# A change to a kernel

A Trainium2 kernel in raw Bass. Each change is traced through the code before it is run; then its result is given, and at the end why.

## The inputs

From the reference program:

~~~python
kernel_name = 'mk_dlrm_tower_d1_rec_r8_d1d704'
~~~

The reference program's inputs, by name, type and shape:

~~~text
dense_ctx: float32 [1024, 16]
ids: int32 [1024, 39]
tbl_0: float32 [1250, 16]
tbl_1: float32 [12500, 16]
tbl_2: float32 [1250, 16]
tbl_3: float32 [12500, 16]
tbl_4: float32 [12500, 16]
tbl_5: float32 [12500, 16]
tbl_6: float32 [125000, 16]
tbl_7: float32 [1000, 16]
tbl_8: float32 [1250, 16]
tbl_9: float32 [12500, 16]
tbl_10: float32 [1000, 16]
tbl_11: float32 [1000, 16]
tbl_12: float32 [125000, 16]
tbl_13: float32 [1250, 16]
tbl_14: float32 [12500, 16]
tbl_15: float32 [125000, 16]
tbl_16: float32 [12500, 16]
tbl_17: float32 [1250, 16]
tbl_18: float32 [12500, 16]
tbl_19: float32 [1000, 16]
tbl_20: float32 [12500, 16]
tbl_21: float32 [1250, 16]
tbl_22: float32 [125000, 16]
tbl_23: float32 [1000, 16]
tbl_24: float32 [1250, 16]
tbl_25: float32 [125000, 16]
tbl_26: float32 [1250, 16]
tbl_27: float32 [12500, 16]
tbl_28: float32 [12500, 16]
tbl_29: float32 [125000, 16]
tbl_30: float32 [12500, 16]
tbl_31: float32 [12500, 16]
tbl_32: float32 [12500, 16]
tbl_33: float32 [1000, 16]
tbl_34: float32 [1250, 16]
tbl_35: float32 [1000, 16]
tbl_36: float32 [1250, 16]
tbl_37: float32 [1250, 16]
tbl_38: float32 [12500, 16]
W_top1: float32 [272, 512]
b_top1: float32 [512]
W_top2: float32 [512, 256]
b_top2: float32 [256]
W_top3: float32 [256, 1]
L0_rec_W1: float32 [128, 39, 39]
L0_rec_b1: float32 [128]
L0_rec_W2: float32 [128, 128, 39]
L0_rec_b2: float32 [128]
~~~

## The kernel

This version passes the check below. Parts that the changes do not touch are left out, as marked.

~~~python
import itertools
from contextlib import ExitStack
import numpy as np
import concourse.bass as bass
from concourse import mybir
from concourse.alu_op_type import AluOpType as ALU
ACT = mybir.ActivationFunctionType
F32 = mybir.dt.float32
F32R = mybir.dt.float32r
I32 = mybir.dt.int32
P = 128
B, M, D = 1024, 39, 16
S = 128
CTX = 16
CTX_ROWS = (0, 32, 64)
CTX_K = CTX_ROWS[-1] + CTX
F1, F2 = 512, 256
BT = 32
Q = P // BT
DT = D // Q
N = DT * P
TILES = B // BT
PAIRS = 2 * TILES
LOOKUPS = -(-M // Q)
LOOKED = 8
HELD = 4
SOON = 6
SHIFTS = (M + 1) // 2
ZP = 15
K1 = P
C1 = -(-(SHIFTS * M - ZP) // K1)
SPLIT = (0, 1, 2, 3, 4, 5)
ZH, ZW, ZL = 2 * M, 96, 112
ONE_H, ONE_L = ZH + ZP, ZW + ZP
MB = 4
MA = 12
MD = M - MA
D_BANKS = -(-MD // MB)
A_BANKS = -(-MA // MB)
D_LAST = 5
ORDER = "DADDDADDAD"
EARLY = 1
LATE = 7
SLOTS = len(ORDER)
TILE_SLOTS = 2 * SLOTS
RING = 3
assert ORDER.count("D") == D_BANKS and ORDER.count("A") == A_BANKS
BK_ACC1, BK_T = 6, 7
STT_PER_PAIR = 2 * MD + 2
ACT_PER_PAIR = 2 * MA
ADDS_PER_PAIR = A_BANKS + 3
LAST_ADDS = 4
LOOKUPS_FIRST, LOOKUPS_NEXT = 3 * LOOKUPS, 5
FIRST_TILES = 2
WARM = 7
GROUPS = ((0, 512), (512, 960), (960, 1024))
def fields(kind, j):
    if kind == "D":
        return range(MB * j, min(MB * j + MB, MD))
    if kind == "L":
        return range(MB * (D_LAST + j), min(MB * (D_LAST + j) + MB, MD))
    return range(MD + MB * j, min(MD + MB * j + MB, M))
def columns(kind, j):
    return slice(fields(kind, j).start * S, fields(kind, j).stop * S)
def d_banks(p):
    return D_LAST if p == PAIRS - 1 else D_BANKS
# ... lines 67 to 72 left out
        for kind in ORDER:
# ... lines 74 to 82 left out
BANK_SLOTS = bank_order()
BANKS = [bank for banks in BANK_SLOTS for bank in banks]
NTH = {bank: n for n, bank in enumerate(BANKS)}
LAST_BANKS = [2 * (n % RING) + sub for n in range(len(BANKS) - 3, len(BANKS)) for sub in range(2)]
TAIL_1, TAIL_2, TAIL_3 = (BK_ACC1, *LAST_BANKS[0:3]), LAST_BANKS[3:5], LAST_BANKS[5]
def stt_count(p, j):
    return p * STT_PER_PAIR + 2 * sum(len(fields("D", k)) for k in range(j + 1)) + 2 * (j == d_banks(p) - 1)
def act_count(p, j):
    return p * ACT_PER_PAIR + 2 * sum(len(fields("A", k)) for k in range(j + 1))
def last_count(j):
    return PAIRS * ACT_PER_PAIR + 2 * sum(len(fields("L", k)) for k in range(j + 1))
def layer1_steps(p, s):
    slot = SLOTS * p + s
    if 2 * slot <= C1:
        return [(1, v) for v in (2 * slot, 2 * slot + 1) if v <= C1]
    for t in range(2, TILES):
        at = TILE_SLOTS * (t - 2)
        first, apart = (15, 1) if t == 2 else (at + 11, 2) if t < SOON else (at + 6, 3)
        v, rest = divmod(slot - first, apart)
        if rest == 0 and 0 <= v <= C1:
            return [(t, v)]
    return []
def is_split(t, v):
    return t >= SOON and v in SPLIT
def splits(t, v):
    return sum(is_split(u, w) for u in range(t + 1) for w in range(C1) if (u, w) <= (t, v))
def split_after(p, j):
    slots = [s for s, kind in enumerate(ORDER) if kind == "D"] + [SLOTS]
    return [at for s in range(slots[j], slots[j + 1]) for at in layer1_steps(p, s) if is_split(*at)]
PUT_DVE, PUT_ACT = (0, 1), (2, 3)
def split_pair(t):
    return 2 * t - 4 if t < SOON else 2 * t - 5
SPLIT_IN = {split_pair(t): t for t in range(2, TILES)}
def turn_step(p, s):
    t = SPLIT_IN.get(p - 1)
    return t if t is not None and s == (3 if t == 2 else 0 if t < SOON else 4) else None
CALM = 4
def lookups(p):
    return 6 if p == 0 or p >= 4 else 5
def high_slots(p):
    return (6, 7) if p == 0 else (4, 5) if p == 2 else (1, 4) if SPLIT_IN[p] < SOON else (3, 6)
CONTEXT_AT, CONTEXT_LOW = (14, 9), (16, 18)
def sums_step(p, s):
    return p // 2 - 1 if p % 2 == 0 and p and s == 5 else None
MLP_AT = {}
for g, tile, at in ((0, 17, (0, 8, 11, 14, 20, 28, 34)), (1, 30, (8, 11, 14, 17, 20, 23, 27))):
    for s, step in zip(at, [(1, c) for c in range(F1 // P)] + [(2, c) for c in range(F2 // P)] + [(3, 0)]):
        MLP_AT[TILE_SLOTS * tile + s] = (g, *step)
def mlp_step(p, s):
    return MLP_AT.get(SLOTS * p + s)
# ... lines 133 to 136 left out
            uses += [("expand", t, v) for t, v in layer1_steps(p, s) if v < C1]
# ... lines 138 to 145 left out
STAGED = staging_uses()
STAGING = list(STAGED)
MLP_STEPS = [use[1:] for use in STAGING if use[0] == "mlp"]
def cin_tower(nc, table, ids_first, ids, first_row, w1a, w1b, fold, w2, b2, sel, ident, rows_sum, wt1, wt1c, bt1, wt2, bt2, wt3, ctx_t, out):
    with ExitStack() as stack:
        def sb(name, shape, dt=F32):
            return stack.enter_context(nc.sbuf_tensor(name, shape, dt))
        def sem(name):
            return stack.enter_context(nc.semaphore(name))
        ps = stack.enter_context(nc.psum_tensor("ps", [P, 8, N], F32))
# ... lines 156 to 162 left out
        x0t = sb("x0t", [P, 2, N], F32R)
        sel_st = sb("sel_st", [2 * M, C1, K1])
        sel_r = sb("sel_r", [2 * M, C1, K1], F32R)
        ident_sb = sb("ident_sb", [P, P])
        rows_sum_sb = sb("rows_sum_sb", [P, BT])
        w1_sb = sb("w1_sb", [K1, C1 + 1, S])
        w1b_sb = sb("w1b_sb", [K1, C1 + 1, S])
        wz = sb("wz", [P, S], F32R)
        w1h = sb("w1h", [K1, C1, S], F32R)
        w1l = sb("w1l", [K1, C1, S], F32R)
# ... lines 173 to 180 left out
        x1 = sb("x1", [S, 2, N])
        x1h = sb("x1h", [S, 2, N], F32R)
        x1l = sb("x1l", [S, 2, N], F32R)
        fy = sb("fy", [P, 2, 2, MA, S])
# ... lines 185 to 223 left out
        s_w2h = sem("s_w2h")
# ... lines 225 to 228 left out
        s_full = sem("s_full")
        s_x0t = sem("s_x0t")
        s_rep0 = sem("s_rep0")
        s_ones = sem("s_ones")
        s_prod = sem("s_prod")
        s_prod_first = sem("s_prod_first")
        s_wzh = sem("s_wzh")
        s_wz = sem("s_wz")
        s_w1h = sem("s_w1h")
        s_w1l = sem("s_w1l")
        s_z1 = sem("s_z1")
        s_sq = sem("s_sq")
        s_zl = sem("s_zl")
        s_late = sem("s_late")
        s_mm1 = sem("s_mm1")
        s_x1h = sem("s_x1h")
        s_x1 = sem("s_x1")
        s_x1l = sem("s_x1l")
        s_y_first = sem("s_y_first")
        s_y = sem("s_y")
# ... lines 249 to 251 left out
        s_p1 = sem("s_p1")
        s_p2t = sem("s_p2t")
        s_hid = sem("s_hid")
        s_tail_mm = sem("s_tail_mm")
        s_tail = sem("s_tail")
        s_out = sem("s_out")
        constants = ((ident_sb[:], ident), (b2_sb[:], b2), (rows_sum_sb[:], rows_sum))
        mlp_weights = ((wt1_sb[:], wt1), (wt1c_sb[:], wt1c), (wt2_sb[:], wt2), (wt3_sb[:], wt3), (bt1_sb[:], bt1),
                       (bt2_sb[:], bt2), (ctx_sb[:], ctx_t))
        def emb(p, sub, m):
            return e[:, p // 2, m, 2 * (p % 2) + sub:2 * (p % 2) + sub + 1]
        def put_in_place(t, k, q):
            return (e[q * BT:(q + 1) * BT, t, k:M:Q, :],
                    looked[k * BT:(k + 1) * BT, t % LOOKED, 0:len(range(k, M, Q)), q * DT:(q + 1) * DT])
        def wait_put(engine, t):
            if t < FIRST_TILES:
                engine.wait_ge(s_put_act, Q * len(PUT_ACT) * (t + 1))
                engine.wait_ge(s_put_dve, Q * len(PUT_DVE) * (t + 1))
            else:
                engine.wait_ge(s_put[t - FIRST_TILES], 16 * Q * Q)
        def multiplied_out(engine, t):
            wait_put(engine, t)
            if t >= LOOKED:
                engine.wait_ge(s_eh, 3 * (t - LOOKED + 1))
            x = [e[:, t, m:m + ZP, :].rearrange("p m d -> p (m d)") for m in (0, SHIFTS - 1)]
            engine.tensor_tensor(prod[:, t % LOOKED, :], *x, ALU.mult).then_inc(s_prod_first if t < FIRST_TILES else s_prod, 1)
        def low_parts(engine, t):
            done, hl = s_el_first if t < FIRST_TILES else s_el, e_hl[:, t % HELD, :, :].rearrange("p m d -> p (m d)")
            engine.wait_ge(s_eh, 3 * t + 1)
            engine.tensor_tensor(hl[:, M * DT:2 * M * DT], e[:, t, :, :].rearrange("p m d -> p (m d)"), hl[:, 0:M * DT],
                                 ALU.subtract).then_inc(done, 1)
            engine.wait_ge(s_eh, 3 * t + 2)
            engine.tensor_tensor(hl[:, ZL * DT:(ZL + ZP) * DT], prod[:, t % LOOKED, :], hl[:, ZH * DT:(ZH + ZP) * DT],
                                 ALU.subtract).then_inc(done, 1)
        def y_bank(n, sub, width):
            return ps[:, 2 * (n % RING) + sub, 0:width]
        def drained(n, sub=1):
            kind, p, j = BANKS[n]
            if kind == "D":
                return s_stt, stt_count(p, j) - (1 - sub)
            count = last_count(j) if kind == "L" else act_count(p, j)
            return s_fy, count - (1 - sub) * len(fields(kind, j))
        P1_OPS = 4
        with nc.Block() as block:
# ... lines 296 to 319 left out
            def _(pool):
                def look_up(n):
                    t, j = divmod(n, LOOKUPS)
                    if j == 0 and t >= LOOKED:
                        wait_put(pool, t - LOOKED)
                    nc.gpsimd.indirect_dma_start(
                        looked[:, t % LOOKED, j, :], None, table, bass.IndirectOffsetOnAxis(rows[:, t, j:j + 1], 0)
                    ).then_inc(s_look[t], 16)
                def added(p, k, j, out, a, b):
                    pool.wait_ge(s_fy, act_count(p, j))
                    if k:
                        pool.wait_ge(s_fsum, ADDS_PER_PAIR * p + k)
                    nc.gpsimd.tensor_tensor(out, a, b, ALU.add).then_inc(s_fsum, 1)
                def first_fields(p):
                    f = fy[:, p % 2, :, 0, :]
                    added(p, 0, 0, f, f, b2_sb[:].rearrange("p (o s) -> p o s", o=1).to_broadcast([P, 2, S]))
                def middle_fields(p):
                    added(p, 1, 1, fy[:, p % 2, :, 0:4, :], fy[:, p % 2, :, 0:4, :], fy[:, p % 2, :, 4:8, :])
                def four_to_two(p, k, j, m):
                    added(p, k, j, fy[:, p % 2, :, m:m + 2, :], fy[:, p % 2, :, m:m + 2, :], fy[:, p % 2, :, m + 2:m + 4, :])
                def last_two(p):
                    added(p, 4, 2, fy[:, p % 2, :, 0:2, :], fy[:, p % 2, :, 0:2, :], fy[:, p % 2, :, 8:10, :])
                def whole_sum(p):
                    if p >= LATE + 2:
                        pool.wait_ge(s_stt, stt_count(p - 2, 0))
                    elif p >= 2:
                        pool.wait_ge(s_late, 2 * (p - 1))
                    added(p, 5, 2, fsum[:, p % 2, :, :], fy[:, p % 2, :, 0, :], fy[:, p % 2, :, 1, :])
                def last_sum():
                    p, h, n = PAIRS - 1, (PAIRS - 2) % 2, ADDS_PER_PAIR * PAIRS
                    pool.wait_ge(s_fy, last_count(0))
                    pool.wait_ge(s_fsum, n)
                    nc.gpsimd.tensor_tensor(fy[:, h, :, 0:2, :], fy[:, h, :, 0:2, :], fy[:, h, :, 2:4, :], ALU.add).then_inc(s_fsum, 1)
                    pool.wait_ge(s_fy, last_count(1))
                    pool.wait_ge(s_fsum, n + 1)
                    nc.gpsimd.tensor_tensor(fy[:, h, :, 0:2, :], fy[:, h, :, 0:2, :], fy[:, h, :, 4:6, :], ALU.add).then_inc(s_fsum, 1)
                    pool.wait_ge(s_fsum, n + 2)
                    nc.gpsimd.tensor_tensor(fy[:, h, :, 0, :], fy[:, h, :, 0, :], fy[:, h, :, 6, :], ALU.add).then_inc(s_fsum, 1)
                    pool.wait_ge(s_stt, stt_count(p - 1, 0))
                    pool.wait_ge(s_fsum, n + 3)
                    nc.gpsimd.tensor_tensor(fsum[:, h, :, :], fy[:, h, :, 0, :], fy[:, h, :, 1, :], ALU.add).then_inc(s_fsum, 1)
                def position_sum(t):
                    pool.wait_ge(s_x1, t + 1)
                    src, n = x1[:, t % 2, :], P1_OPS * t
                    for half, dst in ((2 * P, xs[:]), (P, xt[:]), (2 * BT, xu[:]), (BT, p1[:, t * BT:(t + 1) * BT])):
                        if n:
                            pool.wait_ge(s_p1, n)
                        nc.gpsimd.tensor_tensor(dst, src[:, 0:half], src[:, half:2 * half], ALU.add).then_inc(s_p1, 1)
                        src, n = dst, n + 1
                pool.wait_ge(s_rows, 1)
                for n in range(FIRST_TILES * LOOKUPS):
                    look_up(n)
                pool.wait_ge(s_rows, 2)
                for n in range(FIRST_TILES * LOOKUPS, LOOKUPS_FIRST):
                    look_up(n)
                pool.wait_ge(s_const, 16 * len(constants))
                first_fields(0)
                middle_fields(0)
# ... lines 378 to 391 left out
                    def look_ahead(count):
                        for k in itertools.islice(ahead, count):
                            look_up(k)
# ... lines 395 to 429 left out
            def _(act):
                def scaled_fields(p, j):
                    nth = NTH["A", p, j]
                    if j == 0 and p >= 2:
                        act.wait_ge(s_fsum, ADDS_PER_PAIR * (p - 1))
                    for sub in range(2):
                        act.wait_ge(s_y if sub else s_y_first, nth + 1)
                        for k, m in enumerate(fields("A", j)):
                            nc.scalar.activation(fy[:, p % 2, sub, m - MD, :], ps[:, 2 * (nth % RING) + sub, k * S:(k + 1) * S],
                                                 ACT.Copy, scale=emb(p, sub, m)).then_inc(s_fy, 1)
                def last_scaled_fields(j):
                    p = PAIRS - 1
                    nth = NTH["L", p, j]
                    act.wait_ge(s_fsum, ADDS_PER_PAIR * p)
                    for sub in range(2):
                        act.wait_ge(s_y if sub else s_y_first, nth + 1)
                        for k, m in enumerate(fields("L", j)):
                            nc.scalar.activation(fy[:, (p - 1) % 2, sub, m - MB * D_LAST, :],
                                                 ps[:, 2 * (nth % RING) + sub, k * S:(k + 1) * S],
                                                 ACT.Copy, scale=emb(p, sub, m)).then_inc(s_fy, 1)
                def turned(t):
                    act.wait_ge(s_full, STAGED["turn", t] + 1)
                    if t >= 2:
                        act.wait_ge(s_mm1, C1 * (t - 1))
                    nc.scalar.activation(x0t[:, t % 2, :], ps[:, BK_T, :], ACT.Copy).then_inc(s_x0t, 1)
                def square(t, v):
                    k = C1 * t + v
                    if t == 0:
                        act.wait_ge(s_rep0, v + 1)
                        src = ps[:, v, :]
                    else:
                        act.wait_ge(s_full, STAGED["expand", t, v] + 1)
                        src = ps[:, BK_T, :]
                    if k >= 2:
                        act.wait_ge(s_mm1, k - 1)
                    if is_split(t, v):
                        nc.scalar.activation(zh[:, k % 2, :], src, ACT.Square).then_inc(s_z1, 1)
                        nc.scalar.activation(src, src, ACT.Square).then_inc(s_sq, 1)
                    else:
                        nc.scalar.activation(z1[:, k % 2, :], src, ACT.Square).then_inc(s_z1, 1)
                def first_layer(t):
                    act.wait_ge(s_mm1, C1 * (t + 1))
                    if t >= 2:
                        act.wait_ge(s_y, NTH["D", 2 * (t - 2) + 1, D_BANKS - 1] + 1)
                    nc.scalar.activation(x1h[:, t % 2, :], ps[:, BK_ACC1, :], ACT.Relu).then_inc(s_x1h, 1)
                    if t >= 2:
                        act.wait_ge(s_p1, P1_OPS * (t - 1))
                    nc.scalar.activation(x1[:, t % 2, :], ps[:, BK_ACC1, :], ACT.Relu, scale=0.5).then_inc(s_x1, 1)
                def put(t):
                    act.wait_ge(s_look[t], 16 * LOOKUPS)
                    for k in PUT_ACT:
                        for q in range(Q):
                            nc.scalar.activation(*put_in_place(t, k, q), ACT.Copy).then_inc(s_put_act, 1)
                def high_part(t):
                    wait_put(act, t)
                    if t >= HELD:
                        act.wait_ge(s_full, STAGED["turn", t - HELD] + 1)
                    nc.scalar.activation(e_hl[:, t % HELD, 0:M, :].bitcast(F32R), e[:, t, :, :], ACT.Copy).then_inc(s_eh, 1)
                def products_high(t):
                    if t == 0:
                        act.wait_ge(s_ones, 1)
                    if t < FIRST_TILES:
                        act.wait_ge(s_prod_first, t + 1)
                    else:
                        act.wait_ge(s_prod, t - FIRST_TILES + 1)
                    src = prod[:, t % LOOKED, :].rearrange("p (m d) -> p m d", d=DT)
                    for row in (ZH, ZW):
                        nc.scalar.activation(e_hl[:, t % HELD, row:row + ZP, :].bitcast(F32R), src, ACT.Copy).then_inc(s_eh, 1)
                def context_high():
                    act.wait_ge(s_mlpw, 16 * len(mlp_weights))
                    nc.scalar.activation(ctx_r[:], ctx_sb[:], ACT.Copy).then_inc(s_ctxh, 1)
                    nc.scalar.activation(wt1c_r[:], wt1c_sb[:], ACT.Copy).then_inc(s_ctxh, 1)
                def sums_turned(t):
                    act.wait_ge(s_full, STAGED["sums", t] + 1)
                    nc.scalar.activation(p2t[:, t * BT:(t + 1) * BT], ps[:, BK_T, 0:BT], ACT.Copy).then_inc(s_p2t, 1)
                def mlp(g, layer, c):
                    lo, hi = GROUPS[g]
                    n = hi - lo
                    act.wait_ge(s_full, STAGED["mlp", g, layer, c] + 1)
                    if layer == 1:
                        nc.scalar.activation(hid1[:, c, 0:n], ps[:, BK_T, 0:n], ACT.Relu,
                                             bias=bt1_sb[:, c:c + 1]).then_inc(s_hid, 1)
                    elif layer == 2:
                        nc.scalar.activation(hid2[:, c, 0:n], ps[:, BK_T, 0:n], ACT.Relu,
                                             bias=bt2_sb[:, c:c + 1]).then_inc(s_hid, 1)
                    else:
                        nc.scalar.activation(y_sb[:, lo:hi], ps[0:1, BK_T, 0:n], ACT.Copy).then_inc(s_hid, 1)
                act.wait_ge(s_sel, 16)
                nc.scalar.activation(sel_r[:], sel_st[:], ACT.Copy).then_inc(s_selr, 1)
                act.wait_ge(s_fold, 1)
                nc.scalar.activation(w1_sb[0:M, 0, :], ps[0:M, BK_ACC1, 0:S], ACT.Copy).then_inc(s_w1ok, 1)
                nc.scalar.activation(wz[:], w1_sb[:, C1, :], ACT.Copy, scale=2.0).then_inc(s_wzh, 1)
                act.wait_ge(s_w2a, 16)
                nc.scalar.activation(w2h[:, MD * S:], w2_st[:, MD * S:], ACT.Copy, scale=0.5).then_inc(s_w2h, 1)
                act.wait_ge(s_w1ok, 1)
                nc.scalar.activation(w1h[:], w1_sb[:, 0:C1, :], ACT.Copy).then_inc(s_w1h, 1)
                put(0)
                high_part(0)
                products_high(0)
                turned(0)
                for v in range(C1):
                    square(0, v)
                first_layer(0)
                put(1)
                high_part(1)
                for n, (kind, p, j) in enumerate(BANK_SLOTS[0]):
                    if kind == "A":
                        scaled_fields(p, j)
                    if n == 0:
                        products_high(1)
                    if n == 3:
                        turned(1)
                for p in range(PAIRS):
                    mine = SPLIT_IN.get(p)
                    for s in range(SLOTS):
                        for at in layer1_steps(p, s):
                            if at[1] < C1:
                                square(*at)
                            else:
# ... lines 549 to 569 left out
                for c in range(F1 // P):
                    act.wait_ge(s_tail_mm, c + 1)
                    nc.scalar.activation(hid1[:, c, 0:n], ps[:, TAIL_1[c], 0:n], ACT.Relu, bias=bt1_sb[:, c:c + 1]).then_inc(s_tail, 1)
                for c in range(F2 // P):
                    act.wait_ge(s_tail_mm, F1 // P + c + 1)
                    nc.scalar.activation(hid2[:, c, 0:n], ps[:, TAIL_2[c], 0:n], ACT.Relu,
                                         bias=bt2_sb[:, c:c + 1]).then_inc(s_tail, 1)
                act.wait_ge(s_tail_mm, F1 // P + F2 // P + 1)
                nc.scalar.activation(y_sb[:, lo:hi], ps[0:1, TAIL_3, 0:n], ACT.Copy).then_inc(s_tail, 1)
            @block.vector
            def _(dve):
                def put(t):
                    dve.wait_ge(s_look[t], 16 * LOOKUPS)
                    for k in PUT_DVE:
                        for q in range(Q):
                            nc.vector.tensor_copy(*put_in_place(t, k, q)).then_inc(s_put_dve, 1)
                def w2_low(cols):
                    nc.vector.scalar_tensor_tensor(w2l[:, cols], w2_st[:, cols], 0.5, w2h[:, cols], ALU.mult,
                                                   ALU.subtract).then_inc(s_w2l, 1)
                def square_low(t, v):
                    k = C1 * t + v
                    dve.wait_ge(s_sq, splits(t, v))
                    if k >= 2:
                        dve.wait_ge(s_mm1, k - 1)
                    nc.vector.tensor_tensor(zl[:, k % 2, :], ps[:, BK_T, :], zh[:, k % 2, :], ALU.subtract).then_inc(s_zl, 1)
                def context_low():
                    rows = slice(CTX_ROWS[1], CTX_ROWS[1] + CTX)
                    dve.wait_ge(s_ctxh, 1)
                    nc.vector.tensor_tensor(ctx_r[rows, :], ctx_sb[rows, :], ctx_r[rows, :], ALU.subtract).then_inc(s_ctxl, 1)
                def context_weights_low():
                    rows = slice(CTX_ROWS[2], CTX_ROWS[2] + CTX)
                    dve.wait_ge(s_ctxh, 2)
                    nc.vector.tensor_tensor(wt1c_r[rows, :], wt1c_sb[rows, :], wt1c_r[rows, :], ALU.subtract).then_inc(s_ctxl, 1)
                def first_layer_low(t):
                    dve.wait_ge(s_x1, t + 1)
                    nc.vector.scalar_tensor_tensor(x1l[:, t % 2, :], ps[:, BK_ACC1, :], 0.0, x1h[:, t % 2, :], ALU.max,
                                                   ALU.subtract).then_inc(s_x1l, 1)
                dve.wait_ge(s_ids, 2 * 16)
                row = first_row_sb[:].rearrange("p (o x) -> p o x", o=1)
                nc.vector.tensor_tensor(rows[:, 0:FIRST_TILES, :], ids_sb[:, 0:FIRST_TILES, :],
                                        row.to_broadcast([P, FIRST_TILES, LOOKUPS]), ALU.add).then_inc(s_rows, 1)
                nc.vector.memset(e_hl[:, :, ZH:P, :], 1.0).then_inc(s_ones, 1)
                dve.wait_ge(s_w1, 3 * 16)
                nc.vector.tensor_tensor(w1_sb[:], w1_sb[:], w1b_sb[:], ALU.add).then_inc(s_w1sum, 1)
                dve.wait_ge(s_ids_all, 16)
                nc.vector.tensor_tensor(rows[:, FIRST_TILES:TILES, :], ids_sb[:, FIRST_TILES:TILES, :],
                                        row.to_broadcast([P, TILES - FIRST_TILES, LOOKUPS]), ALU.add).then_inc(s_rows, 1)
                dve.wait_ge(s_wzh, 1)
                nc.vector.scalar_tensor_tensor(wz[ZW:ZL, :], w1_sb[ZW:ZL, C1, :], 2.0, wz[ZW:ZL, :], ALU.mult,
                                               ALU.subtract).then_inc(s_wz, 1)
                put(0)
                multiplied_out(nc.vector, 0)
                low_parts(nc.vector, 0)
                dve.wait_ge(s_w2h, 1)
                for j in range(A_BANKS):
                    w2_low(columns("A", j))
                dve.wait_ge(s_w2d, 16)
                for j in range(D_BANKS + 1):
                    if j < D_BANKS:
                        cols = columns("D", j)
                        nc.vector.tensor_scalar(w2h[:, cols], w2_st[:, cols], 0.5, None, ALU.mult).then_inc(s_w2h, 1)
                    if j:
                        dve.wait_ge(s_w2h, 1 + j)
                        w2_low(columns("D", j - 1))
                dve.wait_ge(s_w1h, 1)
                nc.vector.tensor_tensor(w1l[:], w1_sb[:, 0:C1, :], w1h[:], ALU.subtract).then_inc(s_w1l, 1)
                first_layer_low(0)
                put(1)
                multiplied_out(nc.vector, 1)
                low_parts(nc.vector, 1)
                for p in range(PAIRS):
                    n = p * STT_PER_PAIR
                    last = d_banks(p) - 1
                    for j in range(last + 1):
                        nth = NTH["D", p, j]
                        for k, m in enumerate(fields("D", j)):
                            for sub in range(2):
                                if k == 0:
                                    dve.wait_ge(s_y if sub else s_y_first, nth + 1)
                                if m == 0 and p >= LATE:
                                    dve.wait_ge(s_fsum, ADDS_PER_PAIR * (p + 1))
                                if n >= 2:
                                    dve.wait_ge(s_stt, n - 1)
                                y = ps[:, 2 * (nth % RING) + sub, k * S:(k + 1) * S]
                                if m == 0 and p < LATE:
                                    nc.vector.tensor_scalar(acc[:, sub, :], y, emb(p, sub, m), None, ALU.mult).then_inc(s_stt, 1)
                                    n += 1
                                    continue
                                nc.vector.scalar_tensor_tensor(
                                    acc[:, sub, :] if m < fields("D", last)[-1] else y, y, emb(p, sub, m),
                                    acc[:, sub, :] if m else fsum[:, p % 2, sub, :], ALU.mult, ALU.add).then_inc(s_stt, 1)
                                n += 1
                        if p % 2 == 0 and j == (3 if p else 5) and p // 2 + 1 < TILES:
                            first_layer_low(p // 2 + 1)
                        for at in split_after(p, j):
                            square_low(*at)
                    if p == CONTEXT_LOW[0]:
                        context_low()
                    elif p == CONTEXT_LOW[1]:
                        context_weights_low()
                    for sub in range(2):
                        x2 = ps[:, 2 * (nth % RING) + sub, k * S:(k + 1) * S]
                        if p < LATE:
                            dve.wait_ge(s_fsum, ADDS_PER_PAIR * (p + 1))
                            dve.wait_ge(s_stt, stt_count(p, last) - 3 + sub)
                            nc.vector.scalar_tensor_tensor(x2, x2, 0.0, fsum[:, p % 2, sub, :], ALU.add, ALU.add).then_inc(s_late, 1)
                            dve.wait_ge(s_late, 2 * p + sub + 1)
                        elif p == PAIRS - 1:
                            dve.wait_ge(s_fsum, ADDS_PER_PAIR * PAIRS + LAST_ADDS)
                            dve.wait_ge(s_stt, stt_count(p, last) - 3 + sub)
                            nc.vector.scalar_tensor_tensor(x2, x2, 0.0, fsum[:, (p - 1) % 2, sub, :], ALU.add, ALU.add).then_inc(s_late, 1)
                            dve.wait_ge(s_late, 2 * LATE + sub + 1)
                        mine = p2[:, p // 2 % 2, :]
                        dve.wait_ge(s_stt, n - 1 + sub)
                        if p % 2 or sub:
                            nc.vector.scalar_tensor_tensor(mine, x2, 0.0, mine, ALU.max, ALU.add).then_inc(s_stt, 1)
                        else:
                            if p >= 4:
                                dve.wait_ge(s_full, STAGED["sums", p // 2 - 2] + 1)
                            nc.vector.tensor_scalar(mine, x2, 0.0, None, ALU.max).then_inc(s_stt, 1)
                        n += 1
            @block.tensor
            def _(pe):
                def staging(use):
                    if STAGED[use]:
                        kind, *at = STAGING[STAGED[use] - 1]
                        if kind == "turn":
                            pe.wait_ge(s_x0t, at[0] + 1)
                        elif kind == "expand":
                            if is_split(*at):
                                pe.wait_ge(s_zl, splits(*at))
                            else:
                                pe.wait_ge(s_z1, C1 * at[0] + at[1] + 1)
                        elif kind == "sums":
                            pe.wait_ge(s_p2t, at[0] + 1)
                        else:
                            pe.wait_ge(s_hid, MLP_STEPS.index(tuple(at)) + 1)
                def turn(t):
                    pe.wait_ge(s_eh, 3 * t + 3)
                    if t < FIRST_TILES:
                        pe.wait_ge(s_el_first, 2 * t + 2)
                    else:
                        pe.wait_ge(s_el, 2 * (t - FIRST_TILES) + 2)
                    staging(("turn", t))
                    for d in range(DT):
                        mm = nc.tensor.transpose(ps[:, BK_T, d * P:(d + 1) * P],
                                                 e_hl[:, t % HELD, :, d], ident_sb[:])
                    mm.then_inc(s_full, 1)
                def expand(t, v):
                    if v == 0:
                        pe.wait_ge(s_x0t, t + 1)
                    if t == 0:
                        nc.tensor.matmul(ps[:, v, :], sel_r[:, v, :], x0t[0:2 * M, t % 2, :], start=True,
                                         stop=True).then_inc(s_rep0, 1)
                    else:
                        staging(("expand", t, v))
                        nc.tensor.matmul(ps[:, BK_T, :], sel_r[:, v, :], x0t[0:2 * M, t % 2, :], start=True,
                                         stop=True).then_inc(s_full, 1)
                def layer1_products(t):
                    if t:
                        pe.wait_ge(s_x1l, t)
                    nc.tensor.matmul(ps[:, BK_ACC1, :], wz[:], x0t[:, t % 2, :], start=True, stop=False)
                def layer1(t, v):
                    k = C1 * t + v
                    pe.wait_ge(s_z1, k + 1)
                    if is_split(t, v):
                        nc.tensor.matmul(ps[:, BK_ACC1, :], w1h[:, v, :], zh[:, k % 2, :], start=False, stop=False)
                        nc.tensor.matmul(ps[:, BK_ACC1, :], w1l[:, v, :], zh[:, k % 2, :], start=False, stop=False)
                        pe.wait_ge(s_zl, splits(t, v))
                        mm = nc.tensor.matmul(ps[:, BK_ACC1, :], w1h[:, v, :], zl[:, k % 2, :], start=False, stop=(v == C1 - 1))
                    else:
                        mm = nc.tensor.matmul(ps[:, BK_ACC1, :], w1_sb[:, v, :], z1[:, k % 2, :], start=False,
                                              stop=(v == C1 - 1))
                    mm.then_inc(s_mm1, 1)
                def layer1_at(t, v):
                    if v < C1:
                        expand(t, v)
                    if v:
                        layer1(t, v - 1)
                    else:
                        layer1_products(t)
                def layer2(nth):
                    kind, p, j = BANKS[nth]
                    t, half, mine = p // 2, p % 2, fields(kind, j)
                    if half == 0 and kind == "A" and j == 0:
                        if t:
                            pe.wait_ge(s_x1l, t + 1)
                        else:
                            pe.wait_ge(s_x1h, 1)
                    if p == 0:
                        pe.wait_ge(s_w2l, A_BANKS if kind == "A" else A_BANKS + j + 1)
                    cols = slice(mine.start * S, mine.stop * S)
                    for sub in range(2):
                        at = slice((2 * half + sub) * P, (2 * half + sub + 1) * P)
                        y = y_bank(nth, sub, len(mine) * S)
                        if nth >= RING:
                            pe.wait_ge(*drained(nth - RING, sub))
                        nc.tensor.matmul(y, x1h[:, t % 2, at], w2h[:, cols], start=True, stop=False)
                        nc.tensor.matmul(y, x1h[:, t % 2, at], w2l[:, cols], start=False, stop=False)
                        if nth == 0 and sub == 0:
                            pe.wait_ge(s_x1l, 1)
                        mm = nc.tensor.matmul(y, x1l[:, t % 2, at], w2h[:, cols], start=False, stop=True)
                        mm.then_inc(s_y if sub else s_y_first, 1)
                def sums(t):
                    pe.wait_ge(s_stt, stt_count(2 * t + 1, d_banks(2 * t + 1) - 1))
                    staging(("sums", t))
                    mm = nc.tensor.matmul(ps[:, BK_T, 0:BT], p2[:, t % 2, :], rows_sum_sb[:], start=True, stop=True)
                    mm.then_inc(s_full, 1)
                def mlp(g, layer, c):
                    lo, hi = GROUPS[g]
# ... lines 780 to 796 left out
                    for k, (w, x) in enumerate(terms):
                        mm = nc.tensor.matmul(y, w, x, start=(k == 0), stop=(k == len(terms) - 1))
                    mm.then_inc(s_full, 1)
                pe.wait_ge(s_const, 16 * len(constants))
                pe.wait_ge(s_w1sum, 1)
                for v in range(C1):
                    mm = nc.tensor.matmul(ps[0:M, BK_ACC1, 0:S], fold_sb[:, v, :], w1_sb[:, v, :], start=(v == 0),
                                          stop=(v == C1 - 1))
                mm.then_inc(s_fold, 1)
                for _ in range(WARM):
                    nc.tensor.matmul(ps[:, 0, :], ident_sb[:], w1_sb[:, 1:5, :].rearrange("p c s -> p (c s)"), start=True, stop=True)
                pe.wait_ge(s_selr, 1)
                turn(0)
                pe.wait_ge(s_w1ok, 1)
                pe.wait_ge(s_wz, 1)
                for v in range(C1 + 1):
                    layer1_at(0, v)
                for n, bank in enumerate(BANK_SLOTS[0]):
                    layer2(NTH[bank])
                    if n == 3:
                        turn(1)
                pe.wait_ge(s_w1l, 1)
                for p in range(PAIRS):
                    for s in range(SLOTS):
                        for bank in BANK_SLOTS[1 + SLOTS * p + s]:
                            layer2(NTH[bank])
                        for t, v in layer1_steps(p, s):
                            layer1_at(t, v)
                        if (t := turn_step(p, s)) is not None:
                            turn(t)
                        if (t := sums_step(p, s)) is not None:
# ... lines 828 to 845 left out
                for c in range(F1 // P):
                    f = slice(c * P, (c + 1) * P)
                    nc.tensor.matmul(ps[:, TAIL_1[c], 0:n], wt1_sb[:, 1, f], p2t[:, lo:hi], start=False, stop=True).then_inc(s_tail_mm, 1)
                for c in range(F2 // P):
                    f = slice(c * P, (c + 1) * P)
# ... lines 851 to 860 left out
def pair_rows():
    n = np.arange(C1 * K1).reshape(C1, K1)
    n = n + ZP * (n >= (SHIFTS - 1) * M)
    shift, h = n // M, n % M
    return h, (h + shift) % M, shift, shift < SHIFTS
def selection():
    sel = np.zeros((2 * M, C1, K1), np.float32)
    h, m, _, there = pair_rows()
    for p in range(K1):
        for k in range(C1):
            if there[k, p]:
                sel[[h[k, p], m[k, p]], k, p] = 1
    sel[M:] = sel[:M]
    return sel
def kernel(**inputs):
# ... lines 876 to 901 left out
    arrays = {
# ... lines 903 to 906 left out
        "sel": selection(), "ident": np.eye(P, dtype=np.float32), "rows_sum": np.tile(np.eye(BT, dtype=np.float32), (Q, 1)),
# ... lines 908 to 916 left out
    for name, a in {**arrays, "table": np.concatenate(tables)}.items():
        data[f"in_{name}"] = np.ascontiguousarray(a)
        aps[name] = nc.dram_tensor(f"in_{name}", a.shape, mybir.dt.from_np(a.dtype), kind="ExternalInput").ap()
    out = nc.dram_tensor("out_y", (B, 1), F32, kind="ExternalOutput").ap()
# ... lines 921 to 924 left out
~~~

## The check

Each version is built for the chip and then run in the instruction-level simulator with its race detector on. The run must end, and the outputs must be finite and agree with the reference within bounds. A version can fail by a data race, a semaphore race, a deadlock, NaN or inf, wrong values, a read of memory that it has not written, or a refusal by the build. The simulator fills memory that was never written with NaN and refuses most reads of bytes that still belong to an earlier tile. The race detector takes semaphore waits and drains, with what follows from them, as order. Queue order serves between TensorE's matmuls and transposes, except in the row-tile case below; on another engine it does not order a compute instruction's write after an earlier compute instruction's read, whatever the distance. It also counts as data races, when nothing orders them, two engines on one PSUM bank and 32-partition quadrant, reads included; two matmuls from different row tiles of one tiling mode into one bank and quadrant; and two Pool instructions in which different Q7 cores both read or both write the same 16 partitions, the cores being counted from each operand's start partition. A wait on an engine's compute instruction covers its earlier compute instructions. Most reads of SBUF or PSUM bytes last written under another tensor's name are refused, padding included.

## Change 1, to the kernel above

~~~diff
--- before.py
+++ after.py
@@ -24,12 +24,13 @@
 LOOKUPS = -(-M // Q)
 LOOKED = 8
 HELD = 4
-SOON = 6
+SOON = 5
 SHIFTS = (M + 1) // 2
 ZP = 15
 K1 = P
 C1 = -(-(SHIFTS * M - ZP) // K1)
-SPLIT = (0, 1, 2, 3, 4, 5)
+SPLIT_FROM = 3
+HALF = N // 2
 ZH, ZW, ZL = 2 * M, 96, 112
 ONE_H, ONE_L = ZH + ZP, ZW + ZP
 MB = 4
@@ -103,7 +104,7 @@
             return [(t, v)]
     return []
 def is_split(t, v):
-    return t >= SOON and v in SPLIT
+    return t >= SPLIT_FROM
 def splits(t, v):
     return sum(is_split(u, w) for u in range(t + 1) for w in range(C1) if (u, w) <= (t, v))
 def split_after(p, j):
@@ -236,6 +237,11 @@
         s_wz = sem("s_wz")
         s_w1h = sem("s_w1h")
         s_w1l = sem("s_w1l")
+        s_z_half = sem("s_z_half")
+        s_mm_half = sem("s_mm_half")
+        s_x1h_half = sem("s_x1h_half")
+        s_x1_half = sem("s_x1_half")
+        s_x1l_half = sem("s_x1l_half")
         s_z1 = sem("s_z1")
         s_sq = sem("s_sq")
         s_zl = sem("s_zl")
@@ -258,6 +264,8 @@
         constants = ((ident_sb[:], ident), (b2_sb[:], b2), (rows_sum_sb[:], rows_sum))
         mlp_weights = ((wt1_sb[:], wt1), (wt1c_sb[:], wt1c), (wt2_sb[:], wt2), (wt3_sb[:], wt3), (bt1_sb[:], bt1),
                        (bt2_sb[:], bt2), (ctx_sb[:], ctx_t))
+        def z_half(v, half):
+            return fy[:, 1, v // 3, v % 3 * MB + half * MB // 2:v % 3 * MB + (half + 1) * MB // 2, :].rearrange("p m s -> p (m s)")
         def emb(p, sub, m):
             return e[:, p // 2, m, 2 * (p % 2) + sub:2 * (p % 2) + sub + 1]
         def put_in_place(t, k, q):
@@ -360,6 +368,8 @@
                     nc.gpsimd.tensor_tensor(fsum[:, h, :, :], fy[:, h, :, 0, :], fy[:, h, :, 1, :], ALU.add).then_inc(s_fsum, 1)
                 def position_sum(t):
                     pool.wait_ge(s_x1, t + 1)
+                    if t == 0:
+                        pool.wait_ge(s_x1_half, 1)
                     src, n = x1[:, t % 2, :], P1_OPS * t
                     for half, dst in ((2 * P, xs[:]), (P, xt[:]), (2 * BT, xu[:]), (BT, p1[:, t * BT:(t + 1) * BT])):
                         if n:
@@ -454,19 +464,28 @@
                     nc.scalar.activation(x0t[:, t % 2, :], ps[:, BK_T, :], ACT.Copy).then_inc(s_x0t, 1)
                 def square(t, v):
                     k = C1 * t + v
-                    if t == 0:
-                        act.wait_ge(s_rep0, v + 1)
-                        src = ps[:, v, :]
-                    else:
-                        act.wait_ge(s_full, STAGED["expand", t, v] + 1)
-                        src = ps[:, BK_T, :]
-                    if k >= 2:
-                        act.wait_ge(s_mm1, k - 1)
+                    act.wait_ge(s_full, STAGED["expand", t, v] + 1)
+                    src = ps[:, BK_T, :]
+                    act.wait_ge(s_mm1, k - 1)
                     if is_split(t, v):
                         nc.scalar.activation(zh[:, k % 2, :], src, ACT.Square).then_inc(s_z1, 1)
                         nc.scalar.activation(src, src, ACT.Square).then_inc(s_sq, 1)
                     else:
                         nc.scalar.activation(z1[:, k % 2, :], src, ACT.Square).then_inc(s_z1, 1)
+                def square_half(v, half):
+                    act.wait_ge(s_rep0, v + 1)
+                    nc.scalar.activation(z_half(v, half), ps[:, v, half * HALF:(half + 1) * HALF],
+                                         ACT.Square).then_inc(s_z1 if half else s_z_half, 1)
+                def first_half():
+                    act.wait_ge(s_mm_half, C1)
+                    y = ps[:, BK_ACC1, 0:HALF]
+                    nc.scalar.activation(x1h[:, 0, 0:HALF], y, ACT.Relu).then_inc(s_x1h_half, 1)
+                    nc.scalar.activation(x1[:, 0, 0:HALF], y, ACT.Relu, scale=0.5).then_inc(s_x1_half, 1)
+                def second_half():
+                    act.wait_ge(s_mm1, C1)
+                    y = ps[:, BK_T, HALF:N]
+                    nc.scalar.activation(x1h[:, 0, HALF:N], y, ACT.Relu).then_inc(s_x1h, 1)
+                    nc.scalar.activation(x1[:, 0, HALF:N], y, ACT.Relu, scale=0.5).then_inc(s_x1, 1)
                 def first_layer(t):
                     act.wait_ge(s_mm1, C1 * (t + 1))
                     if t >= 2:
@@ -527,16 +546,17 @@
                 high_part(0)
                 products_high(0)
                 turned(0)
-                for v in range(C1):
-                    square(0, v)
-                first_layer(0)
+                for half in range(2):
+                    for v in range(C1):
+                        square_half(v, half)
+                first_half()
                 put(1)
+                second_half()
                 high_part(1)
+                products_high(1)
                 for n, (kind, p, j) in enumerate(BANK_SLOTS[0]):
                     if kind == "A":
                         scaled_fields(p, j)
-                    if n == 0:
-                        products_high(1)
                     if n == 3:
                         turned(1)
                 for p in range(PAIRS):
@@ -600,6 +620,14 @@
                     rows = slice(CTX_ROWS[2], CTX_ROWS[2] + CTX)
                     dve.wait_ge(s_ctxh, 2)
                     nc.vector.tensor_tensor(wt1c_r[rows, :], wt1c_sb[rows, :], wt1c_r[rows, :], ALU.subtract).then_inc(s_ctxl, 1)
+                def first_half_low():
+                    dve.wait_ge(s_x1_half, 1)
+                    nc.vector.scalar_tensor_tensor(x1l[:, 0, 0:HALF], ps[:, BK_ACC1, 0:HALF], 0.0, x1h[:, 0, 0:HALF], ALU.max,
+                                                   ALU.subtract).then_inc(s_x1l_half, 1)
+                def second_half_low():
+                    dve.wait_ge(s_x1, 1)
+                    nc.vector.scalar_tensor_tensor(x1l[:, 0, HALF:N], ps[:, BK_T, HALF:N], 0.0, x1h[:, 0, HALF:N], ALU.max,
+                                                   ALU.subtract).then_inc(s_x1l, 1)
                 def first_layer_low(t):
                     dve.wait_ge(s_x1, t + 1)
                     nc.vector.scalar_tensor_tensor(x1l[:, t % 2, :], ps[:, BK_ACC1, :], 0.0, x1h[:, t % 2, :], ALU.max,
@@ -617,12 +645,12 @@
                 dve.wait_ge(s_wzh, 1)
                 nc.vector.scalar_tensor_tensor(wz[ZW:ZL, :], w1_sb[ZW:ZL, C1, :], 2.0, wz[ZW:ZL, :], ALU.mult,
                                                ALU.subtract).then_inc(s_wz, 1)
+                dve.wait_ge(s_w2h, 1)
+                for j in range(A_BANKS):
+                    w2_low(columns("A", j))
                 put(0)
                 multiplied_out(nc.vector, 0)
                 low_parts(nc.vector, 0)
-                dve.wait_ge(s_w2h, 1)
-                for j in range(A_BANKS):
-                    w2_low(columns("A", j))
                 dve.wait_ge(s_w2d, 16)
                 for j in range(D_BANKS + 1):
                     if j < D_BANKS:
@@ -631,11 +659,10 @@
                     if j:
                         dve.wait_ge(s_w2h, 1 + j)
                         w2_low(columns("D", j - 1))
-                dve.wait_ge(s_w1h, 1)
-                nc.vector.tensor_tensor(w1l[:], w1_sb[:, 0:C1, :], w1h[:], ALU.subtract).then_inc(s_w1l, 1)
-                first_layer_low(0)
+                first_half_low()
                 put(1)
                 multiplied_out(nc.vector, 1)
+                second_half_low()
                 low_parts(nc.vector, 1)
                 for p in range(PAIRS):
                     n = p * STT_PER_PAIR
@@ -663,6 +690,9 @@
                             first_layer_low(p // 2 + 1)
                         for at in split_after(p, j):
                             square_low(*at)
+                    if p == 1:
+                        dve.wait_ge(s_w1h, 1)
+                        nc.vector.tensor_tensor(w1l[:], w1_sb[:, 0:C1, :], w1h[:], ALU.subtract).then_inc(s_w1l, 1)
                     if p == CONTEXT_LOW[0]:
                         context_low()
                     elif p == CONTEXT_LOW[1]:
@@ -718,21 +748,30 @@
                 def expand(t, v):
                     if v == 0:
                         pe.wait_ge(s_x0t, t + 1)
-                    if t == 0:
-                        nc.tensor.matmul(ps[:, v, :], sel_r[:, v, :], x0t[0:2 * M, t % 2, :], start=True,
-                                         stop=True).then_inc(s_rep0, 1)
-                    else:
-                        staging(("expand", t, v))
-                        nc.tensor.matmul(ps[:, BK_T, :], sel_r[:, v, :], x0t[0:2 * M, t % 2, :], start=True,
-                                         stop=True).then_inc(s_full, 1)
+                    staging(("expand", t, v))
+                    nc.tensor.matmul(ps[:, BK_T, :], sel_r[:, v, :], x0t[0:2 * M, t % 2, :], start=True,
+                                     stop=True).then_inc(s_full, 1)
+                def layer1_first():
+                    pe.wait_ge(s_x0t, 1)
+                    for v in range(C1):
+                        nc.tensor.matmul(ps[:, v, :], sel_r[:, v, :], x0t[0:2 * M, 0, :], start=True, stop=True).then_inc(s_rep0, 1)
+                    for half in range(2):
+                        at = slice(half * HALF, (half + 1) * HALF)
+                        y = ps[:, BK_T if half else BK_ACC1, at]
+                        nc.tensor.matmul(y, wz[:], x0t[:, 0, at], start=True, stop=False)
+                        for v in range(C1):
+                            pe.wait_ge(s_z1 if half else s_z_half, v + 1)
+                            nc.tensor.matmul(y, w1_sb[:, v, :], z_half(v, half), start=False,
+                                             stop=(v == C1 - 1)).then_inc(s_mm1 if half else s_mm_half, 1)
                 def layer1_products(t):
-                    if t:
-                        pe.wait_ge(s_x1l, t)
+                    pe.wait_ge(s_x1l, t)
                     nc.tensor.matmul(ps[:, BK_ACC1, :], wz[:], x0t[:, t % 2, :], start=True, stop=False)
                 def layer1(t, v):
                     k = C1 * t + v
                     pe.wait_ge(s_z1, k + 1)
                     if is_split(t, v):
+                        if splits(t, v) == 1:
+                            pe.wait_ge(s_w1l, 1)
                         nc.tensor.matmul(ps[:, BK_ACC1, :], w1h[:, v, :], zh[:, k % 2, :], start=False, stop=False)
                         nc.tensor.matmul(ps[:, BK_ACC1, :], w1l[:, v, :], zh[:, k % 2, :], start=False, stop=False)
                         pe.wait_ge(s_zl, splits(t, v))
@@ -755,7 +794,10 @@
                         if t:
                             pe.wait_ge(s_x1l, t + 1)
                         else:
-                            pe.wait_ge(s_x1h, 1)
+                            pe.wait_ge(s_x1h_half, 1)
+                    if p == 1 and kind == "A" and j == 0:
+                        pe.wait_ge(s_x1h, 1)
+                        pe.wait_ge(s_x1l, 1)
                     if p == 0:
                         pe.wait_ge(s_w2l, A_BANKS if kind == "A" else A_BANKS + j + 1)
                     cols = slice(mine.start * S, mine.stop * S)
@@ -767,7 +809,7 @@
                         nc.tensor.matmul(y, x1h[:, t % 2, at], w2h[:, cols], start=True, stop=False)
                         nc.tensor.matmul(y, x1h[:, t % 2, at], w2l[:, cols], start=False, stop=False)
                         if nth == 0 and sub == 0:
-                            pe.wait_ge(s_x1l, 1)
+                            pe.wait_ge(s_x1l_half, 1)
                         mm = nc.tensor.matmul(y, x1l[:, t % 2, at], w2h[:, cols], start=False, stop=True)
                         mm.then_inc(s_y if sub else s_y_first, 1)
                 def sums(t):
@@ -809,13 +851,12 @@
                 turn(0)
                 pe.wait_ge(s_w1ok, 1)
                 pe.wait_ge(s_wz, 1)
-                for v in range(C1 + 1):
-                    layer1_at(0, v)
+                layer1_first()
                 for n, bank in enumerate(BANK_SLOTS[0]):
                     layer2(NTH[bank])
                     if n == 3:
+                        pe.wait_ge(s_x1l, 1)
                         turn(1)
-                pe.wait_ge(s_w1l, 1)
                 for p in range(PAIRS):
                     for s in range(SLOTS):
                         for bank in BANK_SLOTS[1 + SLOTS * p + s]:
~~~

### Trace

1. The diff, hunk by hunk.
- Constants: `SOON` 6 to 5; `SPLIT` removed; `SPLIT_FROM = 3`, `HALF = 256`.
- `is_split`: the test on `v` is dropped.
- Five new half semaphores; `z_half` views `fy[:, 1]`.
- Pool: `position_sum(0)` gains a wait on `s_x1_half`.
- ACT: `square` loses its t = 0 branch; `square_half`, `first_half`, `second_half` are added; `products_high(1)` moves.
- DVE: two half low parts are added; `w2_low` for A moves earlier; the `w1l` subtraction moves to the end of p = 1.
- PE: `layer1_first` uses `BK_ACC1` and `BK_T`; a wait on `s_w1l` is added at the first split; the layer 2 waits change; there is a new `s_x1l` wait before `turn(1)`.

2. Is `z_half` in range and disjoint? C1 = ceil((20·39−15)/128) = 6. v = 0 gives sub 0, fields 0:2 or 2:4. v = 4 gives sub 1, fields 4:6 or 6:8. v = 5 gives sub 1, fields 8:10 or 10:12. Each holds 2·128 = 256 columns = `HALF`, and the twelve regions are disjoint inside MA = 12. It is an F32 SBUF operand beside the F32 `w1_sb`. ACT writes each before PE passes `s_z_half >= v + 1` or `s_z1 >= v + 1`. `fy[:, 1]` is next written by `scaled_fields(1, ...)`, after `second_half` has waited for `s_mm1 >= 6`; those increments end the last PE reads. The alias closes.

3. Do the halves collide in PSUM? Half 0 accumulates in bank 6, columns 0:256, and half 1 in bank 7, columns 256:512. `turned(0)` read bank 7 before `s_x0t` reached 1, and `layer1_first` waits for that. While ACT and DVE read bank 6, PE is in other banks. Each half starts with `start=True` in its own bank, so clearing bits over the bank cannot damage the other half. `turn(1)` overwrites bank 7 after `s_x1l >= 1`, which follows `s_x1`. `layer1_products(1)` also has `s_x1l >= 1`, and DVE's earlier `first_half_low` is covered.

4. Can layer 2 overwrite banks 0 to 5 while ACT squares their second halves? `s_x1h_half` is incremented after all twelve `square_half` instructions on ACT, and the first layer 2 bank waits for it. The second positions are read at p = 1 after `s_x1h` and `s_x1l`. This is ordered.

5. Can the start lock up? ACT runs `first_half`, `put(1)`, `second_half`, `high_part(1)`, `products_high(1)`. DVE runs `first_half_low`, `put(1)`, `multiplied_out(1)`, `second_half_low`, `low_parts(1)`. DVE's product needs only the two puts. `products_high(1)` needs that product, which does not depend on it. The moved `w2_low` needs the first `s_w2h`, issued by ACT before `put(0)`. There is no cycle.

6. Does `w1l` arrive in time? The first split matmul is layer1(3, 0). The first step of tile 3 is slot 20 + 11 = 31, in p = 3, while DVE writes `w1l` at the end of p = 1. The branch `splits(t, v) == 1` waits for it there.

7. What does `is_split` now say about the closing step v = C1 = 6? `layer1_steps` returns pairs with `0 <= v <= C1`, and on PE step (t, 6) only runs layer1(t, 5). ACT guards it with `if at[1] < C1`. DVE's list is `for at in layer1_steps(p, s) if is_split(*at)`, with no such guard. Before, `v in SPLIT` rejected 6; now `t >= SPLIT_FROM` accepts it. DVE therefore runs an extra `square_low(t, 6)` for every t from 3 to 31.

8. What does the extra call do at t = 3? Its step is slot 31 + 12 = 43, p = 4, s = 3, after D bank j = 2. k = 24, so it waits for `s_sq >= 6` and `s_mm1 >= 23`, both reachable. It reads `ps[:, BK_T, :]` and `zh[:, 0]`, writes `zl[:, 0]` and increments `s_zl` to 7. That value is `splits(4, 0)`, so the later wait for the real (4, 0) is met too early. Is that alone a race? (4, 0) is at slot 51 and the next expand at 53. Layer 2 `drained` waits on `s_stt` in between may cover DVE's earlier work; `bank_order` is partly left out. The surplus grows by one a tile, but all increments of `s_zl` come from DVE, so this is a miscount rather than competing increments.

9. Does the extra read of bank 7 meet another use? Take t = 5, now in the `at + 6` branch. Its steps are slots 66, 69, ..., 81 for v = 0 to 5 and 84 for v = 6; slot 84 is p = 8, s = 4. `split_pair(6)` = 7, so `turn_step(8, 4)` returns 6: PE issues `turn(6)` in that very slot. Its staging predecessor is expand(5, 5), so it waits for `s_zl >= splits(5, 5)` = 18. The extra `square_low(5, 6)` comes after the real (5, 5), and nothing in that staging wait names it.

10. Could `drained` order it? D slots are 0, 2, 3, 4, 6, 7, 9; slot 4 is D bank j = 3, so DVE issues the extra read after bank j = 3 of p = 8. The prelude's `n == 3` shows at least four banks ahead. With four ahead, PE in slot 84 has waited for `BANKS[85]`, an A bank, and in `s_stt` only for the multiply-adds through j = 0. Those `s_stt` increments precede the extra read and do not cover it. The exact lead is in the unseen part of `bank_order`.

11. Does anything after it help? `square_low` waits only for `s_sq` and `s_mm1 >= 35`, both satisfiable before `turn(6)`. `turn(6)` also waits for `s_eh` and `s_el`, which do not follow this DVE instruction. So PE transposes write all of bank 7 while DVE may read it, and ACT's `turned(6)` reads the same bank. The PSUM page of the Trainium skill says two engines on one bank and quadrant at once collide, reads included. The pattern repeats every tile, with (t, 6) and turn(t+1) sharing slot s = 4.

12. Weighing. The half-tile start closes. The fault is the extra `square_low(t, C1)`: an unordered read of `BK_T` against `turn(t + 1)`, with an `s_zl` surplus that weakens later waits. The extra `zl` values are overwritten before proper use, so wrong values rank behind the race; no cycle appears. The forecast is a data race on PSUM bank 7.

Verdict before the run: it fails with a data race (chance of passing: 6 in 100).

### Result

The version failed with a data race.

~~~text
PsumBankConflict: PSUM bank conflict (core 0): DVE READ(ps) and the earlier PE WRITE(ps) both use PSUM bank 7, partitions 0-31, and nothing orders them: the earlier instruction is PE instruction #402 and engine DVE is only synchronized with PE instructions through #386.
Prior Instruction I-16153 :  PE Matmult wait:S[s_zl]>=6 out=[dt.float32@ps_set+3584:[[4096, 128], [1, 32]]] in=[dt.float32@rows_sum_sb_set:[[32, 128], [1, 32]], dt.float32@p2_set+128:[[256, 128], [1, 128]]] start_tensor_calc=True stop_tensor_calc=True tile_size=(128, 128) tile_position=(0, 0)  update:S[s_full]++1
Current Instruction I-7256 : DVE TensorTensor wait:S[s_mm1]>=23 out=[dt.float32r@zl_set:[[1024, 128], [1, 512]]] in=[dt.float32@ps_set+3584:[[4096, 128], [1, 512]], dt.float32r@zh_set:[[1024, 128], [1, 512]]] op=AluOpType.subtract  update:S[s_zl]++1
~~~

## Trying a fix

Steps 7 and 8 found it: the DVE line's `s_mm1 >= 23` is `k - 1` for `square_low(3, 6)`. The PE line's `s_zl >= 6` is `splits(3, 5)`, the staging wait of `sums(1)`, rather than the `turn` of step 9. Bounding `is_split` removes every such call.

~~~diff
--- before.py
+++ after.py
@@ -105,5 +105,5 @@
     return []
 def is_split(t, v):
-    return t >= SPLIT_FROM
+    return t >= SPLIT_FROM and v < C1
 def splits(t, v):
     return sum(is_split(u, w) for u in range(t + 1) for w in range(C1) if (u, w) <= (t, v))
~~~

DVE gets exactly six low parts for each split tile, so `s_zl` again equals `splits(t, v)` and the next writer of bank 7 waits for the last read. All other callers already pass `v` below `C1`, so no wait or count changes there. The remaining risk is a second fault behind the first, in the changed handling of tiles 3 to 5 or in left-out lines. The printed orders close, so a pass is likely. Chance of passing: 88 in 100.

The patched version passed the check.

The run confirms the patch: the conflict on bank 7 is gone, and neither the handling of tiles 3 to 5 nor a left-out line hid a second fault in the simulator; the patched version was not run on a chip. The patch cures the fault by removing the subtractions that had no square behind them. It adds no wait and keeps all of the half-tile start. No other printed caller of `is_split` needs mending.

## Why change 1 failed

The rule comes from the message and the check: two engines on one PSUM bank and quadrant, reads included, need an order. A wait for a count orders only the work whose increments it counts, with what is ordered before that work. `sums(1)` waits for `s_zl >= 6`, which the six real low parts of tile 3 supply; the extra read of `square_low(3, 6)` comes after them and makes the seventh increment, so nothing orders that read against the matmul's write. Before the change, `v in SPLIT` protected these lines by rejecting the closing step. A chip is exposed too: the Trainium skill's PSUM page says that an overlapping access raises an error and spoils reads.

The trace in hindsight. The trace's forecast was right. Step 7 decided it by finding the extra `square_low(t, 6)`. Step 8 had the reported DVE instruction, but missed `sums(1)` two slots later.

Step 11, "The pattern repeats every tile", is false: the shared slot starts at t = 5. (3, 6) is slot 43 and turn(4) slot 50; (4, 6) is slot 63 and turn(5) slot 64.

Step 12, "overwritten before proper use", is not shown: the extra increment brings `s_zl` to 7, exactly what layer1(4, 0) waits for, so nothing in that wait keeps PE from reading `zl[:, 0]` before the real low part. Whether the `drained` waits on `s_stt` do so rests on the left-out part of `bank_order`.

Step 10's four-bank lead rested on left-out `bank_order`; the turn(6) pair is likely, not reported. The patched version lacks both the extra read and the surplus, and its pass bears out the half-tile start in the simulator.

To carry over. When a membership test on a step index is widened, run every caller over its full index range, closing step included, and check that each extra call has a matching producer, that its reads and writes are ordered against the other uses of their memory, and that its semaphore increment does not meet a wait meant for other work.
